# A change to a kernel

A Trainium2 kernel in raw Bass. Each change is traced through the code before it is run; then its result is given, and at the end why.

## The inputs

From the reference program:

~~~python
kernel_name = 'mk_flamingo_gated_d2_seqx_r4_74d05b'
~~~

The reference program's inputs, by name, type and shape:

~~~text
x: float32 [8, 256, 256]
ctx_512: float32 [8, 120, 128]
g_xattn: float32 [2]
g_ffn: float32 [2]
L0_xattn_Wq: float32 [256, 256]
L0_xattn_bq: float32 [256]
L0_xattn_Wk: float32 [128, 256]
L0_xattn_bk: float32 [256]
L0_xattn_Wv: float32 [128, 256]
L0_xattn_bv: float32 [256]
L0_ffn_gate_w: float32 [12, 256]
L0_ffn_expert_bias: float32 [12]
L0_ffn_w1: float32 [8, 512, 256]
L0_ffn_w2: float32 [8, 256, 512]
L1_xattn_Wq: float32 [256, 256]
L1_xattn_bq: float32 [256]
L1_xattn_Wk: float32 [128, 256]
L1_xattn_bk: float32 [256]
L1_xattn_Wv: float32 [128, 256]
L1_xattn_bv: float32 [256]
L1_xattn_Wo: float32 [256, 256]
L1_xattn_bo: float32 [256]
L1_ffn_weight: float32 [256, 256]
L1_ffn_bias: float32 [256]
~~~

## The kernel

This version passes the check below. Parts that the changes do not touch are left out, as marked.

~~~python
import itertools
from contextlib import ExitStack
import concourse.bass as bass
import numpy as np
from concourse import mybir
ALU = mybir.AluOpType
ACT = mybir.ActivationFunctionType
AX = mybir.AxisListType.X
F32, F32R, BF16, F16, I32 = (mybir.dt.float32, mybir.dt.float32r, mybir.dt.bfloat16, mybir.dt.float16,
                             mybir.dt.int32)
P = 128
B, S, D = 8, 256, 256
LK = 120
U = S // P
TILES = B * U
C = D // P
E_ALL, E_FFN, FF = 12, 8, 512
FC = FF // P
WE = C * FF + FC * D
CHUNK = 512
CHUNKS = E_FFN * WE // CHUNK
LOADS = 8
PER_LOAD = CHUNKS // LOADS
BLOCKS = 2 * TILES + E_FFN - 1
PAIRS = (BLOCKS + 1) // 2
HEADS, DK = 16, 16
NB = 4
HG = HEADS // NB
EPS = 1e-5
# ... lines 30 to 35 stand in the diff
    def mark(self, ins):
        ins.then_inc(self.sem, 1)
        self.n = self.n + 1
        self.seen += 1
    def settle(self):
        self.eng.wait_ge(self.sem, self.n)
# ... lines 42 to 52 left out
def build(nc, x, ctxT, wq0T, wk0, wv0, bq0, bk0, bv0, gateT, gbias, wmoe, wq1, wk1, wv1, wo1,
          bq1, bk1, bv1, bo1, wfT, bf, gains, c_ident, c_tri, c_count, c_token, c_head, out):
    ctx = ExitStack()
    with ctx:
        HB = B // 2 * LK
        def sb(name, shape, dt=F32, stack=ctx):
            return stack.enter_context(nc.sbuf_tensor(name, shape, dt))
# ... lines 60 to 62 left out
        bank = [two[i // 2][:, i % 2 * 512:i % 2 * 512 + 512] for i in range(8)]
        xn_d = nc.dram_tensor("xn_d", [B * S, D], F32).ap()
        y_d = nc.dram_tensor("y_d", [BLOCKS * P, D], F32).ap()
        x_sb = sb("x_sb", [P, TILES * D])
# ... lines 67 to 69 left out
        gain = sb("gain", [P, 4])
        ones = sb("ones", [2, P])
        half = sb("half", [P, U])
        cw = sb("cw", [P, 2 * TILES])
        cz = sb("cz", [P, TILES])
        pos_i = sb("pos_i", [P, 2 * TILES], I32)
        slot_i = sb("slot_i", [P, BLOCKS], I32)
        blk_i = sb("blk_i", [P, PAIRS], I32)
# ... lines 78 to 88 left out
        kmask = sb("kmask", [P, 2])
        wo1_sb = sb("wo1_sb", [P, C, D])
        bq1_sb = sb("bq1_sb", [P, C])
# ... lines 92 to 97 stand in the diff
        bqk = sb("bqk", [1, B * LK], F32, kv)
        kv.close()
        kt1 = sb("kt1", [P, C * B * LK])
# ... lines 101 to 105 left out
        wh = sb("wh", [P, E_FFN * WE], F32R, moe)
        wl = sb("wl", [P, E_FFN * WE], F32R, moe)
        con = ExitStack()
        ctxT_sb = sb("ctxT_sb", [P, B * LK], F32, con)
        wk1_sb = sb("wk1_sb", [P, D], F32, con)
        wv1_sb = sb("wv1_sb", [P, D], F32, con)
        bv1_sb = sb("bv1_sb", [P, D], F32, con)
# ... lines 113 to 119 stand in the diff
        wq0_sb = sb("wq0_sb", [P, C, D], F32, att)
        wk0_sb = sb("wk0_sb", [P, D], F32, att)
        wv0_sb = sb("wv0_sb", [P, D], F32, att)
# ... lines 123 to 126 left out
        gbias_sb = sb("gbias_sb", [P, U * E_ALL], F32, att)
# ... lines 128 to 138 left out
        rt = ExitStack()
        V3 = [P, TILES, E_ALL]
        eq = sb("eq", V3, F32, rt)
        cand = sb("cand", V3, F32, rt)
        left = sb("left", V3, F32, rt)
# ... lines 144 to 170 stand in the diff
        rt.close()
        con.close()
# ... lines 173 to 178 left out
        gh = sb("gh", [P, 2, FF], F32R, ex_)
# ... lines 180 to 183 left out
        wfe = sb("wfe", [P, C * D], I32, ex_)
        ex_.close()
        moe.close()
        xn_sb = sb("xn_sb", [P, TILES * D])
# ... lines 188 to 223 left out
        ye = sb("ye", [P, 2, 2 * D], I32)
# ... lines 225 to 233 left out
        def sems(names):
            return [sem(name) for name in names.split()]
        (ctx_in, x0_in, x_in, x_late_in, gate_in, con_in, wq_in, wv_in, cst_in, wf_in, bf_in, l1_in) = sems(
            "ctx_in x0_in x_in x_late_in gate_in con_in wq_in wv_in cst_in wf_in bf_in l1_in")
        (set_up, gain_ok, act_tick, dve_tick, pool_tick, dve_own, pool_own) = sems(
            "set_up gain_ok act_tick dve_tick pool_tick dve_own pool_own")
        p1_mm, p1_act = sems("p1_mm p1_act")
        (kt_done, kt_ok, kq_done, kq_ok, bqk_ok, v0_done, v0_ok) = sems(
            "kt_done kt_ok kq_done kq_ok bqk_ok v0_done v0_ok")
        (xq_ready, xT_done, xT_copied, scores_done, max_done, exp_done, probT_done, probT_copied, pv_done, x1_done,
         xq1_ready, xT1_done, xT1_copied, logit_done, logit_kept, var0_ok, rstd0_ok, var1_ok, rstd1_ok) = sems(
            "xq_ready xT_done xT_copied scores_done max_done exp_done probT_done probT_copied pv_done x1_done "
# ... lines 246 to 253 stand in the diff
         sel_ok, s_done, max_ok, nmx_ok, nt_done, nmT_ok, st_done, e_ok, pv_done2, vT_ok, w_done, o_ok, ot_done, oT_ok,
         bo_ok, wo_done, x3_ok, var3_ok, rstd3_ok, xc3_ok, xn3_ok, amax_ok) = sems(
# ... lines 256 to 258 left out
        (red_ok, red_done, scale_ok, scale2_ok, one2_ok, bfn_ok, wf8_ok, yq_ok, ym_ok, ye_ok, yt_ok, y8_ok, y8_done, y8T_ok, acc_done,
         zf_ok, of_ok) = sems(
            "red_ok red_done scale_ok scale2_ok one2_ok bfn_ok wf8_ok yq_ok ym_ok ye_ok yt_ok y8_ok y8_done y8T_ok acc_done zf_ok "
# ... lines 262 to 269 left out
        def live(i, k, n):
            return not isinstance(i, int) or 0 <= 2 * i + k + n < BLOCKS
# ... lines 272 to 284 left out
        IN_CTX, IN_CON, IN_CST = 16 * 3, 16 * 4, 16 * 6
        block = ctx.enter_context(nc.Block())
        P1 = [("kt1", m, h) for m in range(C) for h in range(2)] + [("v1", b, 0) for b in range(B)]
# ... lines 288 to 295 stand in the diff
            x4 = x_sb[:].rearrange("p (b n) -> p b n", b=B)
            sp.dma_start(ctxT_sb[:], ctxT).then_inc(ctx_in, 16)
# ... lines 298 to 300 left out
            sp.dma_start(gate_sb[:, :, 0:E_ALL], gateT).then_inc(gate_in, 16)
# ... lines 302 to 304 left out
            for m in range(LOADS):
                c = cols(m, PER_LOAD * CHUNK)
                sp.dma_start(wl[:, c].bitcast(F32), wmoe[:, c]).then_inc(chunk_in[m], 16)
                if m == 0:
                    for dst, src in late:
                        sp.dma_start(dst, src).then_inc(con_in, 16)
            sp.dma_start(wf_sb[:], wfT).then_inc(wf_in, 16)
# ... lines 312 to 318 left out
            for dst, src in ((wq1_sb, wq1), (bq1_sb, bq1), (wo1_sb, wo1)):
                sp.dma_start(dst[:], src).then_inc(l1_in, 16)
# ... lines 321 to 339 left out
            sp.wait_ge(y_done, BLOCKS)
# ... lines 341 to 348 left out
        def _(pool):
# ... lines 350 to 352 left out
            pool.dma_start(count[:], c_count).then_inc(cst_in, 16)
            pool.dma_start(token[:], c_token).then_inc(cst_in, 16)
# ... lines 355 to 359 left out
            pool.memset(gate_sb[:, :, E_ALL:GATES], 0.0)
            pool.memset(ones[:], 1.0).then_inc(set_up, 1)
            pool.wait_ge(set_up, 1)
            own = Chain(pool, pool_own, pool_tick)
            def root(b, rstd_t, var_t, less_t, out_sem):
                own.mark(pool.tensor_tensor(rstd_t[:, b, :], var_t[:, b, :], half[:], ALU.pow))
                own.settle()
                pool.tensor_tensor(less_t[:, b, :], less_t[:, b, :], rstd_t[:, b, :], ALU.mult).then_inc(out_sem, 1)
            def root0(b):
                pool.wait_ge(var0_ok, b + 1)
                root(b, rstd0, var0, less0, rstd0_ok)
            def root1(b):
                pool.wait_ge(var1_ok, b + 1)
                root(b, rstd1, var1, less1, rstd1_ok)
            def low(j):
                pool.wait_ge(split_h, j + 1)
                c = cols(j, CHUNK)
                pool.tensor_tensor(wl[:, c], wl[:, c].bitcast(F32), wh[:, c], ALU.subtract).then_inc(split_l, 1)
            pieces = iter(j for j in range(CHUNKS) if j not in VECTOR_LOW)
            def low_next(t, k):
# ... lines 380 to 396 stand in the diff
                pool.indirect_dma_start(xg[:, n % 2, :], None, xn_d, bass.IndirectOffsetOnAxis(
                    ap=slot_i[:, n:n + 1], axis=0)).then_inc(gathered[n % 2], 16)
            for n in range(BLOCKS):
                gather(n)
            def fetch(b, u):
                wait(pool, x2_ok, 2 * (b - 2) + u + 1)
                for k in range(2):
                    t = (2 * b + u) + k * TILES
# ... lines 405 to 412 left out
            def split_keys(b):
                wait(pool, know_ok, b)
                own.mark(pool.tensor_copy(kpart[:, 0].bitcast(F32R), kt1[:, cols(b, C * LK)]))
                own.settle()
                pool.tensor_tensor(kpart[:, 1], kt1[:, cols(b, C * LK)], kpart[:, 0], ALU.subtract).then_inc(kp_ok, 1)
# ... lines 418 to 421 left out
            pool.wait_ge(y_done, BLOCKS)
# ... lines 423 to 426 left out
            for k in range(2):
                pool.wait_ge(y_stored[k], 16 * ((BLOCKS + 1 - k) // 2))
# ... lines 429 to 440 left out
            def scaled_up(b):
                wait(pool, ye_ok, b - 1)
                pool.tensor_scalar(ym[:, b % 2, :], xn_sb[:, cols(b, U * D)], red[:, 12:13], None,
                                   ALU.mult).then_inc(ym_ok, 1)
# ... lines 445 to 448 left out
        def _(act):
            for dst, src in ((wk0_sb, wk0), (bk0_sb, bk0)):
                act.dma_start(dst[:], src).then_inc(ctx_in, 16)
            for dst, src in ((wq0_sb, wq0T), (bq0_sb, bq0)):
                act.dma_start(dst[:], src).then_inc(wq_in, 16)
# ... lines 454 to 456 left out
            nc.scalar.activation(gain[:], gains_sb[:], ACT.Tanh).then_inc(gain_ok, 1)
# ... lines 458 to 465 left out
            def copy_xT(b):
                act.wait_ge(xT_done, b + 1)
                wait(act, scores_done, b - 1)
                nc.scalar.activation(xT[:, b % 2, :], bank[7][:], ACT.Copy).then_inc(xT_copied, 1)
# ... lines 470 to 476 left out
            def copy_probT(b):
                act.wait_ge(probT_done, b + 1)
                wait(act, pv_done, b)
                nc.scalar.activation(probT[:], bank[0][0:LK, 0:S], ACT.Copy).then_inc(probT_copied, 1)
            def norm0(b):
                act.wait_ge(rstd0_ok, b + 1)
                wait(act, xT_done, b - 1)
                for u in range(U):
                    ins = nc.scalar.activation(xq[:, b % 2, u * D:(u + 1) * D], x_sb[:, cols(2 * b + u, D)], ACT.Identity,
                                               scale=rstd0[:, b, u:u + 1], bias=less0[:, b, u:u + 1])
                ins.then_inc(xq_ready, 1)
            def norm1(b):
# ... lines 489 to 491 left out
                for u in range(U):
                    ins = nc.scalar.activation(xq1[:, b % 2, u * D:(u + 1) * D], x_sb[:, cols(2 * b + u, D)], ACT.Identity,
                                               scale=rstd1[:, b, u:u + 1], bias=less1[:, b, u:u + 1])
                ins.then_inc(xq1_ready, 1)
            def high(j):
                act.wait_ge(chunk_in[j // PER_LOAD], 16)
                c = cols(j, CHUNK)
                nc.scalar.activation(wh[:, c], wl[:, c].bitcast(F32), ACT.Copy).then_inc(split_h, 1)
            pieces = iter(range(CHUNKS))
            def high_next(t, k):
                if t >= HIGH_FROM[k]:
                    for j in itertools.islice(pieces, 1):
# ... lines 504 to 518 left out
                high_next(t, 3)
                if 0 <= t - 1 < B:
                    copy_xT(t - 1)
# ... lines 522 to 528 stand in the diff
                act.wait_ge(p1_mm, n + 1)
                if what == "kt1":
                    half_of = kt1[:].rearrange("p (b c k) -> p b c k", b=B, c=C)[:, h * B // 2:(h + 1) * B // 2, m, :]
# ... lines 532 to 534 left out
                else:
                    nc.scalar.activation(v1[:, m * D:(m + 1) * D], p1_bank(n)[0:LK, 0:D], ACT.Copy).then_inc(p1_act, 1)
            act.wait_ge(dif_ok, 1)
            nc.scalar.activation(ex[:], dif[:], ACT.Exp).then_inc(ex_ok, 1)
            def xh_of(i, k):
                wait(act, xgT_done, 2 * i + k + 1)
                wait(act, h_done, 2 * i + k - 1)
                nc.scalar.activation(xh[:, k, :], bank[k][:, 0:D], ACT.Copy).then_inc(xh_ok, 1)
            def th_of(i, k):
                wait(act, h_done, 2 * i + k + 1)
                wait(act, gate_ok, 2 * i + k)
                nc.scalar.activation(th[:], bank[2 + k][:], ACT.Tanh, scale=0.5).then_inc(th_ok, 1)
            def gh_of(i, k):
                wait(act, g_done, 2 * i + k + 1)
                wait(act, y_done, 2 * i + k - 1)
                nc.scalar.activation(gh[:, k, :], bank[4 + k][:], ACT.Copy).then_inc(gh_ok, 1)
            def keep_y(i, k):
                wait(act, y_done, 2 * i + k + 1)
                wait(act, y_stored[k], 16 * i)
                nc.scalar.activation(y_sb[:, k, :], bank[6 + k][:, 0:D], ACT.Copy).then_inc(y_kept, 1)
            def slot(i, k):
                if live(i, k, 0):
                    keep_y(i, k)
                if live(i, k, 4):
                    xh_of(*ahead_of(i, k, 4))
                if live(i, k, 3):
                    th_of(*ahead_of(i, k, 3))
                if live(i, k, 2):
                    gh_of(*ahead_of(i, k, 2))
            def pair(i):
                slot(i, 0)
                slot(i, 1)
# ... lines 567 to 579 left out
            def norm2(b):
                act.wait_ge(rstd2_ok, b + 1)
                act.wait_ge(xc2_ok, b + 1)
                for u in range(U):
                    ins = nc.scalar.activation(xq2[:, b % 2, u, :], xq2[:, b % 2, u, :], ACT.Copy,
                                               scale=rstd2[:, b % 2, u:u + 1])
                ins.then_inc(xn2_ok, 1)
            def copy_xT2(b):
                act.wait_ge(xt_done, b + 1)
                wait(act, q_done, b)
                nc.scalar.activation(xT2[:].rearrange("p c s -> p (c s)"), bank[0][:], ACT.Copy).then_inc(xt_ok, 1)
# ... lines 591 to 604 left out
            def copy_max(b):
                act.wait_ge(nt_done, b + 1)
                wait(act, st_done, 2 * b)
                nc.scalar.activation(nmT[:], bank[1][:, 0:S], ACT.Copy).then_inc(nmT_ok, 1)
# ... lines 609 to 612 left out
            def copy_values(b, r):
                act.wait_ge(pv_done2, 4 * b + 2 * r + 2)
                wait(act, w_done, 2 * (b - 1) + r + 1)
                nc.scalar.activation(vT[:, r, :], bank[r][:], ACT.Copy).then_inc(vT_ok, 1)
            def copy_oT(b):
                act.wait_ge(ot_done, 2 * b + 2)
                wait(act, wo_done, b)
                nc.scalar.activation(oT[:].rearrange("p c s -> p (c s)"), bank[1][:], ACT.Copy).then_inc(oT_ok, 1)
# ... lines 621 to 634 left out
            nc.scalar.activation(one2[:], ones[:], ACT.Copy).then_inc(one2_ok, 1)
# ... lines 636 to 661 left out
            def scaled(b):
                wait(act, yt_ok, b - 2)
                nc.scalar.activation(yq[:, b % 3, :], xn_sb[:, cols(b, U * D)], ACT.Copy,
                                     scale=red[:, 6:7]).then_inc(yq_ok, 1)
            def copy_y8T(b):
                act.wait_ge(y8_done, b + 1)
                wait(act, acc_done, b - 1)
                nc.scalar.activation(y8T[:, b % 2, :], bank[2 + b % 2][:].bitcast(BF16)[:, 0:C * S],
                                     ACT.Copy).then_inc(y8T_ok, 1)
            def rescale(b):
                act.wait_ge(acc_done, b + 1)
                wait(act, of_ok, b - 1)
                nc.scalar.activation(zf[:, b % 2, :], bank[4 + b % 4][:], ACT.Copy, scale=red[:, 13:14]).then_inc(zf_ok, 1)
# ... lines 675 to 684 left out
        def _(dve):
            own = Chain(dve, dve_own, dve_tick)
            def norm_stats(b, stat_t, mean_t, less_t, var_t, out_sem):
# ... lines 688 to 696 left out
                dve.tensor_reduce(var_t[:, b, :], mean_t[:, b, :, 1:3], AX, ALU.add).then_inc(out_sem, 1)
# ... lines 698 to 708 left out
            def copy_v0(b):
                dve.wait_ge(v0_done, b + 1)
                dve.scalar_tensor_tensor(v0[:, b, 0:D], bank[4][0:LK, 0:D], gain[0:LK, 0:1], bv0g[0:LK, :], ALU.mult,
                                         ALU.add).then_inc(v0_ok, 1)
# ... lines 713 to 717 left out
            def add_x1(b):
# ... lines 719 to 722 left out
                for u in range(U):
                    ins = dve.scalar_tensor_tensor(tile_of(b, u), at[:, u, 0:D], rsum[:, u:u + 1], tile_of(b, u), ALU.mult,
                                                   ALU.add)
# ... lines 726 to 733 left out
            def low(j):
                dve.wait_ge(split_h, j + 1)
                c = cols(j, CHUNK)
                dve.tensor_tensor(wl[:, c], wl[:, c].bitcast(F32), wh[:, c], ALU.subtract).then_inc(split_d, 1)
            def logits_of(b):
                dve.wait_ge(logit_done, b + 1)
                dve.tensor_tensor(logit[:, cols(b, U * E_ALL)].rearrange("p (u e) -> p u e", u=U),
                                  bank[5][:, 0:U * GATES].rearrange("p (u e) -> p u e", u=U)[:, :, 0:E_ALL],
                                  gbias_sb[:].rearrange("p (u e) -> p u e", u=U), ALU.add).then_inc(logit_kept, 1)
            dve.wait_ge(set_up, 1)
            def then(ins):
                own.mark(ins)
                own.settle()
            def wide(ap, n):
                return ap.unsqueeze(2).to_broadcast([P, ap.shape[1], n])
# ... lines 749 to 768 stand in the diff
                if 0 <= t - 3 < B:
                    copy_bqk(t - 3)
                if t == 3:
                    dve.wait_ge(wv_in, 32)
                    dve.wait_ge(gain_ok, 1)
                    own.mark(dve.tensor_tensor(bv0g[:], bv0_sb[:], gain[:, 0:1].to_broadcast([P, D]), ALU.mult))
                    own.settle()
                    dve.wait_ge(cst_in, IN_CST)
                    dve.tensor_tensor(before[:], over(count[:, 0:E_FFN], E_FFN), wide(count[:, 0:E_FFN], E_FFN),
                                      ALU.is_lt)
                if 0 <= t - 3 < B:
                    copy_v0(t - 3)
                if 0 <= t - 4 < B:
# ... lines 782 to 789 stand in the diff
                    dve.wait_ge(gate_in, 32)
# ... lines 791 to 797 stand in the diff
                    copy_kq(t - 2)
# ... lines 799 to 807 stand in the diff
            dve.tensor_scalar(prod[:, :, :, E_FFN], valid[:], -1.0, -float(FAR), ALU.add, ALU.mult)
            for k in range(2):
# ... lines 810 to 842 stand in the diff
            for k, n in enumerate((1, 3, 4)):
                ins = dve.scalar_tensor_tensor(blk_i[:] if k == 2 else blks[:, k, :], blk[:, n:n + BLOCKS:2],
                                               float(E_FFN ** (k + 1)), blks[:, k - 1, :] if k else blk[:, 0:BLOCKS:2],
                                               ALU.mult, ALU.add)
# ... lines 847 to 869 stand in the diff
            def gate_of(i, k):
                wait(dve, th_ok, 2 * i + k + 1)
                wait(dve, g_done, 2 * i + k - 1)
                dve.scalar_tensor_tensor(gate[:, k, :], th[:], 1.0, bank[2 + k][:], ALU.add, ALU.mult).then_inc(gate_ok, 1)
            def gl_of(i, k):
                wait(dve, gh_ok, 2 * i + k + 1)
                dve.tensor_tensor(gl[:, k, :], bank[4 + k][:], gh[:, k, :], ALU.subtract).then_inc(gl_ok, 1)
            def slot(i, k):
                if live(i, k, 4):
                    xl_of(*ahead_of(i, k, 4))
                if live(i, k, 3):
                    gate_of(*ahead_of(i, k, 3))
                if live(i, k, 2):
                    gl_of(*ahead_of(i, k, 2))
            def pair(i):
                slot(i, 0)
                slot(i, 1)
            def pair_xz(i):
                for k in range(2):
                    slot(i, k)
                    if k == 0:
                        wait_apart(dve, xz_in, 16 * i, dve_tick)
                    t = 2 * i + (k - 2)
# ... lines 893 to 900 stand in the diff
                pair(i)
            for i in range(PAIRS - 3, PAIRS):
                pair(i)
            def combine(b, u):
                t = cols(2 * b + u, D)
                dve.wait_ge(y_here[b % 2][u], 32 * (b // 2 + 1))
                for k in range(2):
                    ins = dve.scalar_tensor_tensor(x_sb[:, t], yg[:, b % 2, u, k, :],
                                                   cw[:, cols((2 * b + u) + k * TILES, 1)], x_sb[:, t], ALU.mult, ALU.add)
# ... lines 910 to 915 left out
            def spread(stat_t, mean_t, var_t, less_t, out_sem):
# ... lines 917 to 919 left out
                dve.tensor_scalar(less_t, mean_t[:, :, 0], -1.0, None, ALU.mult)
                dve.tensor_scalar(var_t, mean_t[:, :, 1], EPS, None, ALU.add).then_inc(out_sem, 1)
# ... lines 922 to 931 left out
            def maxima(b, u, p):
                dve.wait_ge(s_done, 2 * b + u + 1)
                src = ring(ring_of_scores(b, u) + p)[:].rearrange("p (j n) -> p j n", j=2)[:, :, 0:HG * LK]
                dve.tensor_reduce(nm[:, u, 2 * HG * p:2 * HG * (p + 1)].rearrange("p (j h) -> p j h", j=2),
                                  src.rearrange("p j (h k) -> p j h k", k=LK), AX, ALU.max, negate=True).then_inc(max_ok, 1)
            def split_max(b):
# ... lines 938 to 940 left out
                src = nm[:].rearrange("p u (j i) -> p (u j) i", i=HG)
                then(dve.tensor_copy(at[:, :, 0:2 * HG:2].bitcast(F32R), src))
                dve.tensor_tensor(at[:, :, 1:2 * HG:2], src, at[:, :, 0:2 * HG:2], ALU.subtract).then_inc(nmx_ok, 1)
            def divide(b, r):
# ... lines 945 to 948 left out
                dve.tensor_tensor(att_o[:, r].rearrange("p u (h d) -> p (u h) d", d=DK), at[:, :, 0:DK],
                                  wide(rsum2[:, r, :], DK), ALU.mult).then_inc(o_ok, 1)
            def add_attention(b):
# ... lines 952 to 954 left out
                dve.scalar_tensor_tensor(x_sb[:, t], bank[1][:], gain[:, 2:3], x_sb[:, t], ALU.mult,
                                         ALU.add).then_inc(x3_ok, 1)
# ... lines 957 to 963 left out
            def largest_of(b):
                dve.wait_ge(xn3_ok, b + 1)
                dve.tensor_reduce(amx[:, b:b + 1], xn_sb[:, cols(b, U * D)], AX, ALU.max,
                                  apply_absolute_value=True).then_inc(amax_ok, 1)
            def quantise_wf():
# ... lines 969 to 972 left out
                dve.scalar_tensor_tensor(wf8[:], wfe[:].bitcast(F32), LEAST, wf_sb[:], ALU.max,
                                         ALU.subtract).then_inc(wf8_ok, 1)
            quantise_wf()
            dve.wait_ge(l1_in, 16 * 4)
            dve.wait_ge(y_done, BLOCKS)
# ... lines 978 to 981 left out
            dve.scalar_tensor_tensor(bo2[:], boh[:].bitcast(F32), ident[0:2, 1:2], bon[:], ALU.mult,
                                     ALU.subtract).then_inc(bo_ok, 1)
# ... lines 984 to 986 left out
            dve.tensor_copy(sel[:], wide(own_head[:], LK)).then_inc(sel_ok, 1)
# ... lines 988 to 1014 left out
            dve.tensor_reduce(red[:, 0:1], amx[:], AX, ALU.max, apply_absolute_value=True).then_inc(red_ok, 1)
# ... lines 1016 to 1021 left out
            dve.tensor_scalar(ym[:, 0, :], xn_sb[:, 0:U * D], red[:, 12:13], None, ALU.mult).then_inc(ym_ok, 1)
            then(dve.reciprocal(red[:, 8:9], red[:, 6:7]))
            dve.tensor_scalar(red[:, 13:14], red[:, 8:9], red[:, 9:10], None, ALU.mult).then_inc(scale2_ok, 1)
# ... lines 1025 to 1029 left out
            def push(b):
# ... lines 1031 to 1033 left out
                dve.scalar_tensor_tensor(yt[:, b % 2, :], ye[:, b % 2, :].bitcast(F32), LEAST, yq[:, b % 3, :], ALU.max,
                                         ALU.add).then_inc(yt_ok, 1)
            def pull(b):
                dve.wait_ge(yt_ok, b + 1)
                wait(dve, y8_done, b - 1)
                dve.scalar_tensor_tensor(y8[:, b % 2, :], ye[:, b % 2, :].bitcast(F32), LEAST, yt[:, b % 2, :], ALU.max,
                                         ALU.subtract).then_inc(y8_ok, 1)
            def add_ffn(b):
                dve.wait_ge(zf_ok, b + 1)
                wait(dve, stored[b % 4], 16 * (b // 4))
                dve.scalar_tensor_tensor(of[:, b % 4, :], zf[:, b % 2, :], gain[:, 3:4], x_sb[:, cols(b, U * D)],
                                         ALU.mult, ALU.add).then_inc(of_ok, 1)
# ... lines 1046 to 1052 left out
            dve.scalar_tensor_tensor(bfn[:], bfh[:].bitcast(F32), ident[0:2, 1:2], bfp[:], ALU.mult,
                                     ALU.subtract).then_inc(bfn_ok, 1)
# ... lines 1055 to 1065 left out
        def _(pe):
# ... lines 1067 to 1133 left out
            def gate_of(b):
                pe.wait_ge(xT1_copied, b + 1)
                wait(pe, logit_kept, b)
# ... lines 1137 to 1143 left out
            def products1(lo, hi):
                for n, (what, m, h) in list(enumerate(P1))[lo:hi]:
                    wait(pe, p1_act, n - 3)
                    if what == "kt1":
                        ins = pe.matmul(p1_bank(n)[:, 0:HB], wk1_sb[:, m * P:(m + 1) * P], ctxT_sb[:, h * HB:(h + 1) * HB],
                                        start=True, stop=True)
                    else:
                        pe.matmul(p1_bank(n)[0:LK, 0:D], ctxT_sb[:, m * LK:(m + 1) * LK], wv1_sb[:], start=True, stop=False)
                        ins = pe.matmul(p1_bank(n)[0:LK, 0:D], ones[0:1, 0:LK], bv1_sb[0:1, :], start=False, stop=True)
                    ins.then_inc(p1_mm, 1)
            for t in range(B + 9):
                if 0 <= t - 5 < B:
# ... lines 1156 to 1161 stand in the diff
                    pe.wait_ge(cst_in, IN_CST)
                    pe.wait_ge(set_up, 1)
# ... lines 1164 to 1176 left out
                    keys0(t)
                if 0 <= t - 3 < B:
# ... lines 1179 to 1189 stand in the diff
            for n in range(1, TILES + 1):
# ... lines 1191 to 1212 stand in the diff
            def y_of(i, k, e):
                wait(pe, gl_ok, 2 * i + k + 1)
# ... lines 1215 to 1260 left out
            def pair(i):
                e = experts(i)
                for k in range(2):
                    if live(i, k, 0):
                        y_of(i, k, e[k])
                    mix(i, k, e[2 + k])
# ... lines 1267 to 1367 left out
            pe.wait_ge(y_kept, BLOCKS)
# ... lines 1369 to 1462 left out
~~~

## The check

Each version is built for the chip and then run in the instruction-level simulator with its race detector on. The run must end, and the outputs must be finite and agree with the reference within bounds. A version can fail by a data race, a semaphore race, a deadlock, NaN or inf, wrong values, a read of memory that it has not written, or a refusal by the build. The simulator fills memory that was never written with NaN and refuses most reads of bytes that still belong to an earlier tile.

## Change 1, to the kernel above

~~~diff
--- before.py
+++ after.py
@@ -30,6 +30,7 @@
 GATES = 32
 FP8_MAX = 448.0
 EXPONENT, HALF_BIT, LEAST = 0x7F800000, 0x00400000, 1.5 * 2.0 ** 14
+BLOCK_UP, HALF_BLOCK = 1.5 * 2.0 ** 23 * P, (P - 1) / 2
 class Chain:
     def __init__(self, eng, sem, tick):
         self.eng, self.sem, self.tick, self.n, self.seen = eng, sem, tick, 0, 0
@@ -92,6 +93,11 @@
         wf_sb = sb("wf_sb", [P, C * D])
         red = sb("red", [P, 16])
         wf8 = sb("wf8", [P, C * D], BF16)
+        dif = sb("dif", [P, TILES])
+        ex = sb("ex", [P, TILES])
+        wgt = sb("wgt", [P, 2, TILES])
+        valid = sb("valid", [P, 2, TILES])
+        wval = sb("wval", [P, 2, TILES])
         kv = ExitStack()
         kq = sb("kq", [P, B * C * LK], F32, kv)
         v0 = sb("v0", [LK, B, D + 1], F32, kv)
@@ -113,7 +119,6 @@
         tri = sb("tri", [P, 2 * P], BF16, con)
         count = sb("count", [P, P], F32, con)
         before = sb("before", [P, E_FFN, E_FFN], F32, con)
-        count16 = sb("count16", [P, P], F16, con)
         token = sb("token", [P, 2 * TILES], F32, con)
         logit = sb("logit", [P, TILES * E_ALL], F32, con)
         att = ExitStack()
@@ -144,27 +149,22 @@
         hot = sb("hot", [P, 2, TILES, E_ALL], F32, rt)
         top = sb("top", [P, 2, TILES], F32, rt)
         pick = sb("pick", [P, TILES], F32, rt)
-        dif = sb("dif", [P, TILES], F32, rt)
-        ex = sb("ex", [P, TILES], F32, rt)
-        wgt = sb("wgt", [P, 2, TILES], F32, rt)
-        valid = sb("valid", [P, 2, TILES], F32, rt)
-        wval = sb("wval", [P, 2, TILES], F32, rt)
         pairs = sb("pairs", [P, TILES + 1, E_FFN], BF16, rt)
-        cnt_i = sb("cnt_i", [P, E_FFN], I32, rt)
-        nb_i = sb("nb_i", [P, E_FFN], I32, rt)
-        nb = sb("nb", [P, E_FFN], F32, rt)
+        rows_up = sb("rows_up", [P, E_FFN], F32, rt)
         ahead = sb("ahead", [P, E_FFN, E_FFN], F32, rt)
         first = sb("first", [P, E_FFN], F32, rt)
         place = sb("place", [P, TILES, E_FFN], F32, rt)
         prod = sb("prod", [P, 2, TILES, E_FFN + 1], F32, rt)
         pos = sb("pos", [P, 2 * TILES], F32, rt)
-        place_i = sb("place_i", [P, 2 * TILES], I32, rt)
-        row_i = sb("row_i", [P, 2 * TILES], I32, rt)
-        col_i = sb("col_i", [P, 2 * TILES], I32, rt)
-        row = sb("row", [P, 2 * TILES], F32, rt)
-        col = sb("col", [P, 2 * TILES], F32, rt)
-        onerow = sb("onerow", [P, 2, 8, P], F16, rt)
-        tokcol = sb("tokcol", [P, 2 * TILES, BLOCKS], F16, rt)
+        up = sb("up", [P, 2 * TILES], F32, rt)
+        row = sb("row", [P, TILES, 2], F16, rt)
+        col = sb("col", [P, TILES, 2], F16, rt)
+        token16 = sb("token16", [P, TILES, 2], F16, rt)
+        rows_are = sb("rows_are", [P, P, 2], F16, rt)
+        cols_are = sb("cols_are", [P, BLOCKS, 2], F16, rt)
+        onerow = sb("onerow", [P, 2, 4, P, 2], F16, rt)
+        onecol = sb("onecol", [P, TILES, BLOCKS, 2], F16, rt)
+        tokcol = sb("tokcol", [P, TILES, BLOCKS, 2], F16, rt)
         cmp = sb("cmp", [P, BLOCKS + 4, E_FFN - 1], F32, rt)
         blk = sb("blk", [P, BLOCKS + 4], F32, rt)
         blks = sb("blks", [P, 2, PAIRS], F32, rt)
@@ -246,8 +246,8 @@
             "xq1_ready xT1_done xT1_copied logit_done logit_kept var0_ok rstd0_ok var1_ok rstd1_ok")
         xn_stored = [sem(f"xn_stored{k}") for k in range(2)]
         split_h, split_l, split_d = sems("split_h split_l split_d")
-        (pairs_ok, rank_done, dif_ok, ex_ok, onerow_ok, onerow_used, slots_done, slots_kept, blocks_kept, count16_ok) = sems(
-            "pairs_ok rank_done dif_ok ex_ok onerow_ok onerow_used slots_done slots_kept blocks_kept count16_ok")
+        (pairs_ok, rank_done, dif_ok, ex_ok, onerow_ok, onerow_used, slots_done, slots_kept, blocks_kept, iota_ok) = sems(
+            "pairs_ok rank_done dif_ok ex_ok onerow_ok onerow_used slots_done slots_kept blocks_kept iota_ok")
         (xz_in, xz_used, xgT_done, xh_ok, xl_ok, h_done, th_ok, gate_ok, g_done, gh_ok, gl_ok, y_done, y_kept) = sems(
             "xz_in xz_used xgT_done xh_ok xl_ok h_done th_ok gate_ok g_done gh_ok gl_ok y_done y_kept")
         (x2_ok, st2_ok, var2_ok, rstd2_ok, xc2_ok, xn2_ok, xt_done, xt_ok, q_done, q_ok, ql_ok, kp_ok, know_ok, v_ok,
@@ -288,8 +288,9 @@
         def p1_bank(n):
             return bank[(0, 1, 6, 7)[n % 4]]
         HIGH_FROM, LOW_FROM = (8, 2, 2, 2), (4, 4, 9, 3)
-        EARLY, FAR = TILES - 2 * U, 64 * P
-        VECTOR_LOW, VECTOR_FROM = (18, 22, 24, 26), 9
+        FAR = 64 * P
+        VECTOR_LOW, VECTOR_FROM = (7, 10, 13, 16), 5
+        LOW_LATE = {B: 3, B + 1: 4, B + 2: 3, B + 3: 2, B + 4: CHUNKS}
         @block.sync
         def _(sp):
             xv = x.rearrange("(b p u) n -> p b (u n)", p=P, u=U)
@@ -380,17 +381,18 @@
                 if t >= LOW_FROM[k]:
                     for j in itertools.islice(pieces, 1):
                         low(j)
-            for t in range(B + 9):
+            for t in range(B):
                 low_next(t, 0)
                 low_next(t, 1)
-                if t < B:
-                    root0(t)
+                root0(t)
                 low_next(t, 2)
                 low_next(t, 3)
-                if 0 <= t - 5 < B:
+                if 0 <= t - 5:
                     root1(t - 5)
-            for j in pieces:
-                low(j)
+            for t in range(B, B + 5):
+                root1(t - 5)
+                for j in itertools.islice(pieces, LOW_LATE[t]):
+                    low(j)
             pool.wait_ge(slots_kept, 1)
             def gather(n):
                 wait(pool, xgT_done, n - 1)
@@ -522,7 +524,10 @@
             for j in pieces:
                 high(j)
             nc.scalar.activation(identb[:], ident[:], ACT.Copy)
-            nc.scalar.activation(count16[:], count[:], ACT.Copy).then_inc(count16_ok, 1)
+            nc.scalar.activation(rows_are[:], count[:].unsqueeze(2).to_broadcast([P, P, 2]), ACT.Copy, scale=-1.0)
+            nc.scalar.activation(cols_are[:], count[:, 0:BLOCKS].unsqueeze(2).to_broadcast([P, BLOCKS, 2]), ACT.Copy,
+                                 scale=float(P))
+            nc.scalar.activation(token16[:].rearrange("p t k -> p (t k)"), token[:], ACT.Copy).then_inc(iota_ok, 1)
             act.wait_ge(con_in, IN_CON)
             act.wait_ge(pv_done, B)
             for n, (what, m, h) in enumerate(P1):
@@ -749,20 +754,11 @@
             def over(ap, n):
                 return ap.unsqueeze(1).to_broadcast([P, n, ap.shape[1]])
             lg = logit[:].rearrange("p (t e) -> p t e", e=E_ALL)
-            def choose(k, src, i, n):
-                then(dve.tensor_tensor(eq[:, i:n], src, wide(top[:, k, i:n], E_ALL), ALU.is_equal))
-                then(dve.scalar_tensor_tensor(cand[:, i:n], eq[:, i:n], -64.0, over(count[:, 0:E_ALL], n - i), ALU.mult,
-                                              ALU.add))
-                then(dve.tensor_reduce(pick[:, i:n], cand[:, i:n], AX, ALU.min))
-                then(dve.tensor_tensor(hot[:, k, i:n], cand[:, i:n], wide(pick[:, i:n], E_ALL), ALU.is_equal))
-            def best(i, n):
-                dve.wait_ge(logit_kept, n // U)
-                then(dve.tensor_reduce(top[:, 0, i:n], lg[:, i:n], AX, ALU.max))
-                choose(0, lg[:, i:n], i, n)
-                then(dve.scalar_tensor_tensor(left[:, i:n], hot[:, 0, i:n], -3.0e38, lg[:, i:n], ALU.mult, ALU.add))
-                then(dve.tensor_reduce(top[:, 1, i:n], left[:, i:n], AX, ALU.max))
-            def second(i, n):
-                choose(1, left[:, i:n], i, n)
+            def choose(k, src):
+                then(dve.tensor_tensor(eq[:], src, wide(top[:, k], E_ALL), ALU.is_equal))
+                then(dve.scalar_tensor_tensor(cand[:], eq[:], -64.0, over(count[:, 0:E_ALL], TILES), ALU.mult, ALU.add))
+                then(dve.tensor_reduce(pick[:], cand[:], AX, ALU.min))
+                then(dve.tensor_tensor(hot[:, k], cand[:], wide(pick[:], E_ALL), ALU.is_equal))
             for t in range(B + 9):
                 if t < B:
                     stats0(t)
@@ -782,8 +778,6 @@
                     max0_of(t - 4)
                 if 0 <= t - 8 < B:
                     copy_xT1(t - 8)
-                if t == B + 7:
-                    best(0, EARLY)
                 if 0 <= t - 5 < B:
                     add_x1(t - 5)
                 if t == 9:
@@ -791,7 +785,8 @@
                 if 0 <= t - 9 < B:
                     logits_of(t - 9)
                 if t == B + 7:
-                    second(0, EARLY)
+                    dve.wait_ge(wf_in, 16)
+                    dve.tensor_reduce(red[:, 1:2], wf_sb[:], AX, ALU.max, apply_absolute_value=True).then_inc(red_ok, 1)
                 if 0 <= t - 5 < B:
                     stats1(t - 5)
                 if 0 <= t - 2 < B:
@@ -799,9 +794,13 @@
                 if 0 <= t - VECTOR_FROM < len(VECTOR_LOW):
                     low(VECTOR_LOW[t - VECTOR_FROM])
             dve.memset(pairs[:, TILES, :], 0.0)
-            best(EARLY, TILES)
+            dve.wait_ge(logit_kept, B)
+            then(dve.tensor_reduce(top[:, 0], lg, AX, ALU.max))
+            choose(0, lg)
+            then(dve.scalar_tensor_tensor(left[:], hot[:, 0], -3.0e38, lg, ALU.mult, ALU.add))
+            then(dve.tensor_reduce(top[:, 1], left[:], AX, ALU.max))
             dve.tensor_tensor(dif[:], top[:, 1, :], top[:, 0, :], ALU.subtract).then_inc(dif_ok, 1)
-            second(EARLY, TILES)
+            choose(1, left[:])
             dve.tensor_tensor(pairs[:, 0:TILES], hot[:, 0, :, 0:E_FFN], hot[:, 1, :, 0:E_FFN], ALU.add).then_inc(pairs_ok, 1)
             then(dve.tensor_reduce(valid[:].rearrange("p k t -> p (k t)"),
                                    hot[:].rearrange("p k t e -> p (k t) e")[:, :, 0:E_FFN], AX, ALU.add))
@@ -810,33 +809,30 @@
                 dve.wait_ge(xn_stored[k], 16 * (B // 2))
             dve.wait_ge(rank_done, 1)
             ranks = bank[2][:, 0:P].rearrange("p (t e) -> p t e", e=E_FFN)
-            then(dve.tensor_scalar(cnt_i[:], bank[2][:, P:P + E_FFN], P - 1.0, None, ALU.add))
-            then(dve.tensor_scalar(nb_i[:], cnt_i[:], 7, None, ALU.arith_shift_right))
-            then(dve.tensor_copy(nb[:], nb_i[:]))
-            then(dve.tensor_tensor(ahead[:], before[:], over(nb[:], E_FFN), ALU.mult))
+            then(dve.tensor_scalar(rows_up[:], bank[2][:, P:P + E_FFN], HALF_BLOCK, BLOCK_UP, ALU.add, ALU.add))
+            then(dve.scalar_tensor_tensor(ahead[:], over(rows_up[:], E_FFN), -BLOCK_UP, before[:], ALU.add, ALU.mult))
             then(dve.tensor_reduce(first[:], ahead[:], AX, ALU.add))
-            then(dve.scalar_tensor_tensor(place[:], over(first[:], TILES), float(P), ranks, ALU.mult, ALU.add))
+            then(dve.tensor_tensor(place[:], over(first[:], TILES), ranks, ALU.add))
             then(dve.tensor_tensor(prod[:, :, :, 0:E_FFN], hot[:, :, :, 0:E_FFN],
                                    place[:].unsqueeze(1).to_broadcast([P, 2, TILES, E_FFN]), ALU.mult))
             then(dve.tensor_reduce(pos[:], prod[:].rearrange("p k t e -> p (k t) e"), AX, ALU.add))
-            then(dve.tensor_copy(place_i[:], pos[:]))
-            dve.tensor_scalar(row_i[:], place_i[:], P - 1, None, ALU.bitwise_and)
-            then(dve.tensor_scalar(col_i[:], place_i[:], 7, None, ALU.arith_shift_right))
-            dve.tensor_copy(row[:], row_i[:])
-            then(dve.tensor_copy(col[:], col_i[:]))
-            dve.wait_ge(count16_ok, 1)
+            then(dve.tensor_scalar(up[:], pos[:], -HALF_BLOCK, BLOCK_UP, ALU.add, ALU.add))
+            dve.tensor_scalar(col[:].rearrange("p t k -> p (t k)"), up[:], -BLOCK_UP, None, ALU.add)
+            then(dve.scalar_tensor_tensor(row[:].rearrange("p t k -> p (t k)"), up[:], -BLOCK_UP, pos[:], ALU.add,
+                                          ALU.subtract))
+            def by_two(ap, n, m):
+                return ap.unsqueeze(2).to_broadcast([P, n, m, 2])
+            dve.wait_ge(iota_ok, 1)
+            then(dve.tensor_tensor(onecol[:], cols_are[:].unsqueeze(1).to_broadcast([P, TILES, BLOCKS, 2]),
+                                   by_two(col[:], TILES, BLOCKS), ALU.is_equal))
+            then(dve.tensor_tensor(tokcol[:], onecol[:], by_two(token16[:], TILES, BLOCKS), ALU.mult))
             for n in range(4):
-                for t in range(8 * n, 8 * n + 8):
-                    dve.tensor_scalar(tokcol[:, t, :], count16[:, 0:BLOCKS], col[:, t:t + 1], token[:, t:t + 1],
-                                      ALU.is_equal, ALU.mult)
                 wait(dve, onerow_used, n - 1)
-                for m in range(8):
-                    ins = dve.tensor_scalar(onerow[:, n % 2, m, :], count16[:], row[:, 8 * n + m:8 * n + m + 1], None,
-                                            ALU.is_equal)
-                ins.then_inc(onerow_ok, 1)
+                dve.tensor_tensor(onerow[:, n % 2], rows_are[:].unsqueeze(1).to_broadcast([P, 4, P, 2]),
+                                  by_two(row[:, 4 * n:4 * n + 4], 4, P), ALU.is_equal).then_inc(onerow_ok, 1)
             dve.tensor_scalar(pos_i[:], pos[:], float(BLOCKS * P - 1), None, ALU.min)
-            then(dve.tensor_tensor(cmp[:], over(first[:, 1:E_FFN], BLOCKS + 4), wide(count[:, 0:BLOCKS + 4], E_FFN - 1),
-                                   ALU.is_le))
+            then(dve.scalar_tensor_tensor(cmp[:], over(first[:, 1:E_FFN], BLOCKS + 4), 1.0 / P,
+                                          wide(count[:, 0:BLOCKS + 4], E_FFN - 1), ALU.mult, ALU.is_le))
             dve.wait_ge(slots_done, 1)
             dve.tensor_copy(slot_i[:], bank[3][:, 0:BLOCKS]).then_inc(slots_kept, 1)
             then(dve.tensor_reduce(blk[:], cmp[:], AX, ALU.add))
@@ -847,23 +843,24 @@
                 if k < 2:
                     then(ins)
             ins.then_inc(blocks_kept, 1)
-            dve.wait_ge(wf_in, 16)
-            dve.tensor_reduce(red[:, 1:2], wf_sb[:], AX, ALU.max, apply_absolute_value=True).then_inc(red_ok, 1)
-            dve.wait_ge(ex_ok, 1)
-            then(dve.tensor_scalar(dif[:], ex[:], 1.0, None, ALU.add))
-            then(dve.reciprocal(wgt[:, 0, :], dif[:]))
-            then(dve.tensor_tensor(wgt[:, 1, :], wgt[:, 0, :], ex[:], ALU.mult))
-            then(dve.tensor_tensor(wval[:], wgt[:], valid[:], ALU.mult))
-            then(dve.tensor_scalar(cw[:], wval[:].rearrange("p k t -> p (k t)"), gain[:, 1:2], 0.5, ALU.mult, ALU.mult))
-            then(dve.tensor_tensor(wgt[:], wgt[:], wval[:], ALU.subtract))
-            then(dve.tensor_tensor(cz[:], wgt[:, 0, :], wgt[:, 1, :], ALU.add))
-            then(dve.tensor_scalar(cz[:], cz[:], gain[:, 1:2], None, ALU.mult))
             dve.wait_ge(red_done, 1)
-            then(dve.tensor_reduce(red[:, 3:4], bank[4][:, 0:P], AX, ALU.max))
-            then(dve.tensor_scalar(red[:, 3:4], red[:, 3:4], 1e-12, None, ALU.max))
-            then(dve.reciprocal(red[:, 5:6], red[:, 3:4]))
-            then(dve.tensor_scalar(red[:, 7:8], red[:, 5:6], FP8_MAX, FP8_MAX, ALU.mult, ALU.min))
-            then(dve.reciprocal(red[:, 9:10], red[:, 7:8]))
+            own.mark(dve.tensor_reduce(red[:, 3:4], bank[4][:, 0:P], AX, ALU.max))
+            def weights():
+                dve.wait_ge(ex_ok, 1)
+                then(dve.tensor_scalar(dif[:], ex[:], 1.0, None, ALU.add))
+                then(dve.reciprocal(wgt[:, 0, :], dif[:]))
+                then(dve.tensor_tensor(wgt[:, 1, :], wgt[:, 0, :], ex[:], ALU.mult))
+                then(dve.tensor_tensor(wval[:], wgt[:], valid[:], ALU.mult))
+                then(dve.tensor_scalar(cw[:], wval[:].rearrange("p k t -> p (k t)"), gain[:, 1:2], 0.5, ALU.mult, ALU.mult))
+                then(dve.tensor_tensor(wgt[:], wgt[:], wval[:], ALU.subtract))
+                then(dve.tensor_tensor(cz[:], wgt[:, 0, :], wgt[:, 1, :], ALU.add))
+                then(dve.tensor_scalar(cz[:], cz[:], gain[:, 1:2], None, ALU.mult))
+            def scale_of_wf():
+                own.settle()
+                then(dve.tensor_scalar(red[:, 3:4], red[:, 3:4], 1e-12, None, ALU.max))
+                then(dve.reciprocal(red[:, 5:6], red[:, 3:4]))
+                then(dve.tensor_scalar(red[:, 7:8], red[:, 5:6], FP8_MAX, FP8_MAX, ALU.mult, ALU.min))
+                then(dve.reciprocal(red[:, 9:10], red[:, 7:8]))
             def xl_of(i, k):
                 wait(dve, xh_ok, 2 * i + k + 1)
                 dve.tensor_tensor(xl[:, k, :], bank[k][:, 0:D], xh[:, k, :], ALU.subtract).then_inc(xl_ok, 1)
@@ -893,8 +890,12 @@
                     ins = dve.scalar_tensor_tensor(x_sb[:, cols(t, D)], xz[:, k * D:(k + 1) * D], cz[:, cols(t, 1)],
                                                    x_sb[:, cols(t, D)], ALU.mult, ALU.add)
                 ins.then_inc(xz_used, 1)
-            for i in range(-2, 1):
-                pair(i)
+            slot(-2, 0)
+            scale_of_wf()
+            slot(-2, 1)
+            weights()
+            pair(-1)
+            pair(0)
             with dve.Fori(1, B + 1) as i:
                 pair_xz(i)
             with dve.Fori(B + 1, PAIRS - 3) as i:
@@ -1156,6 +1157,9 @@
                     attend(t - 5)
                 if t == 9:
                     pe.wait_ge(gate_in, 32)
+                if t == B + 5:
+                    pe.wait_ge(con_in, IN_CON)
+                    products1(0, 1)
                 if 0 <= t - 9 < B:
                     gate_of(t - 9)
                 if t == 2:
@@ -1179,11 +1183,11 @@
                     scores0(t - 3)
                 if 0 <= t - 7 < B:
                     transpose_x1(t - 7)
-            pe.wait_ge(con_in, IN_CON)
-            products1(0, 4)
             def whole(c, n, b):
                 pe.wait_ge(red_ok, n)
                 pe.transpose(bank[b][:, 0:P], red[:, c:c + 1].to_broadcast([P, P]), ident[:]).then_inc(red_done, 1)
+            whole(1, 1, 4)
+            products1(1, 6)
             pe.wait_ge(pairs_ok, 1)
             pm, W = pairs[:].rearrange("p t e -> p (t e)"), P + E_FFN
             pe.matmul(bank[2][:, 0:W], tri[:, 0:P], pm, start=True, stop=False, skip_group_check=True)
@@ -1191,22 +1195,19 @@
                 ins = pe.matmul(bank[2][:, n * E_FFN:W], tri[:, P:2 * P], pm[:, 0:W - n * E_FFN], start=False,
                                 stop=n == TILES, skip_group_check=True)
             ins.then_inc(rank_done, 1)
-            products1(4, 8)
+            products1(6, 10)
             for n in range(4):
                 pe.wait_ge(onerow_ok, n + 1)
                 for m in range(8):
-                    ins = pe.matmul(bank[3][:, 0:BLOCKS], onerow[:, n % 2, m, :], tokcol[:, 8 * n + m, :],
-                                    start=(n == m == 0), stop=(n == 3 and m == 7))
+                    ins = pe.matmul(bank[3][:, 0:BLOCKS], onerow[:, n % 2, m // 2, :, m % 2],
+                                    tokcol[:, 4 * n + m // 2, :, m % 2], start=(n == m == 0), stop=(n == 3 and m == 7))
                 ins.then_inc(onerow_used if n < 3 else slots_done, 1)
-                if n in (0, 2):
-                    products1(8 + n // 2, 9 + n // 2)
             products1(10, len(P1))
             pe.wait_ge(split_l, CHUNKS - len(VECTOR_LOW))
             pe.wait_ge(split_d, len(VECTOR_LOW))
             pe.wait_ge(blocks_kept, 1)
             pe.wait_ge(slots_kept, 1)
             pe.wait_ge(p1_act, len(P1))
-            whole(1, 1, 4)
             def experts(i):
                 e = pe.value_load(blk_i[0:1, cols(i, 1)], min_val=0, max_val=E_FFN ** 4 - 1)
                 return [e // E_FFN ** k % E_FFN * WE for k in range(4)]
~~~

### Trace

1. The hunks, in order.
   - Constants `BLOCK_UP` = 1.5·2^30 and `HALF_BLOCK` = 63.5.
   - `dif, ex, wgt, valid, wval` move to the permanent stack.
   - `count16` leaves `con`.
   - The `rt` list changes: `rows_up, up, row, col, token16, rows_are, cols_are, onerow, onecol, tokcol`.
   - `count16_ok` becomes `iota_ok`.
   - `VECTOR_LOW`, `VECTOR_FROM` and `LOW_LATE` change, with the GpSimd loop.
   - ScalarE writes `rows_are, cols_are, token16`.
   - VectorE: one-shot `choose`, an early `red[:, 1:2]` reduce, float rounding for shifts, wide one-hot compares, deferred `weights` and `scale_of_wf`.
   - PE: `products1` regrouped, `whole(1, 1, 4)` earlier, new matmul indices.

2. Does `rows_up` equal ceil(cnt/128)·128? In [2^30, 2^31) the fp32 spacing is 128.
   - cnt 0 gives 63.5 → 0; cnt 1 gives 64.5 → 128; cnt 128 gives 191.5 → 128; cnt 129 gives 192.5 → 256. The half offset leaves no tie.
   - `ahead` = (rows_up − BLOCK_UP)·before, so `first` is in rows. `place` = first + ranks then matches, with one PSUM input.
   - `cmp` scales by 1/128, which is exact.

3. Is `up` floor(pos/128)·128?
   - pos 0: −63.5 → 0; pos 127: 63.5 → 0; pos 128: 64.5 → 128.
   - `row` = (up − BLOCK_UP) − pos = −(pos mod 128), matching `rows_are` = −count. The case −0 against +0 compares equal as floats.
   - `col` reaches 38·128 = 4864, or 8192 for an unused pair; both are exact in F16. 8192 matches no column. Tokens up to 2047 are exact in F16.

4. Indices. `pos` has 32 columns, and flat column j goes to (j//2, j%2) in `row`, `col` and `token16` alike.
   - n=0, m=0 takes `onerow[:, 0, 0, :, 0]` with `tokcol[:, 0, :, 0]`, column 0.
   - n=2, m=5 takes t=10, k=1, column 21.
   - n=3, m=7 takes t=15, k=1, column 31.
   - The patterns are [P,4,128,2] and [P,16,39,2], three free dims, as wide as the `prod` multiply. F16 stationary with step 2 stays inside the row.

5. VectorE ordering. `col` is written without a mark, then `row` is marked and settled. The later completion follows the earlier one on this strict FIFO engine. `tokcol` settles before the first `onerow_ok`. `onerow` slot n%2 is rewritten at n=2 after `onerow_used` ≥ 1 and at n=3 after ≥ 2. That closes.

6. GpSimd count: WE = 2048, CHUNKS = 32, 28 pieces for GpSimd.
   - Loop t=0..7 issues 1 + 4·3 = 13, ending at j=15. The late trips issue 3, 4, 3, 2 and the last 3, total 28.
   - root1 gets b=0,1,2 and then 3..7.

7. Could those waits form a cycle?
   - At t=7 j=15 needs `split_h` ≥ 16 before `root1(2)`. ScalarE issues three highs a trip from t=2: 15 after t=6, 18 after t=7.
   - VectorE `low(7)` at t=5 needs 8 (9 after t=4). `low(10)` at t=6 needs 11 (12 after t=5). `low(13)` at t=7 needs 14 (15 after t=6). `low(16)` at t=8 needs 17 (18 after t=7).
   - GpSimd t=8 needs 20 before `root1(4)`; ScalarE has 22 after its t=8.
   - The ScalarE trip for `norm1` is left out. A lag of one trip leaves no cycle.

8. Early `red`: VectorE waits `wf_in` at t=15. The SP load of `wf_sb` follows the chunk loads, and no printed wait before it depends on VectorE. `whole` waits `red_ok` ≥ 1, which also follows `copy_v0(7)` on VectorE, the printed reader of bank 4. Products use banks 0, 1, 6 and 7. The next bank 4 writer is the g stage, which follows `gate_ok`; `gate_of(0, 0)` comes after the reduce of `bank[4]` on VectorE. Closed for printed users.

9. `products1(0, 1)` at t=13 writes bank 0. The last probT there is b=7, consumed by `attend(7)` at t=12 after its copy. It has no `p1_act` wait.
   - `products1(1, 6)` needs `p1_act` ≥ 2 at most; ScalarE reaches its P1 loop on `con_in` and `pv_done`, both met by then.
   - Banks 1, 6 and 7 are first rewritten after `red_ok`, behind `copy_xT1(7)`.
   - `products1(6, 10)` needs ≥ 6, and 10, 11 need ≥ 8. ScalarE `ex` comes after twelve copies, and VectorE wants it only in `weights`. No cycle.

10. Deferred weights. `slot(-2, 0)` runs `xl_of(0, 0)`, which writes memory that may reuse `rt`. `weights` then reads `ex, wgt, valid, wval, dif`, all now permanent. `red` and `cw, cz` are permanent too. `own.settle()` covers the marked reduce of `red[:, 3:4]`. `cz` is ready before `pair_xz(1)` and `cw` before `combine`.

11. The new ScalarE writes: `count16` stood in `con`, while `rows_are` stands in `rt`, over `att` bytes. The writes precede `act.wait_ge(pv_done, B)`. Which `att` tensor is under them?
   - By sizes alone, `rt` offset: 4032 + 272 + 32 + 256 + 32 + 512 + 1152 + 128 + 128 + 64 + 64 = 6672 for `token16`, 6736 for `rows_are`, ending at 7404 with `cols_are`.
   - In `att`, the weights take 4096, followed by small biases, `bv0_sb`, the gate weights and `gbias_sb`.
   - If `bq0_sb` and `bk0_sb` are small, `gbias_sb` ends near 5500, below 6672. What follows is in left-out lines.
   - Buffers of the first attention are dead, since `norm1(7)` waits on `rstd1_ok`, which follows `add_x1(7)`. Of what follows `gbias_sb`, only `xq1`, its transposed copy or late statistics would still be live. The printed lines put none of them there.

12. `xg` is filled after `slots_kept` while VectorE still reads `cmp` and writes `blk`. `cmp` moves from about 23.6 KB to 25.6 KB past the start of `con`. The place of `xg` is left out, so no overlap can be shown. The growth of 512 permanent bytes and 2 KB of `rt` is small beside the later scratch.

13. ScalarE reads `token` as well as `count`. Both loads raise `cst_in`, and the full count of six is the wait used elsewhere. The ScalarE wait itself is left out.

14. Weighing: arithmetic, indices, counts and semaphores all close. The riskiest access is the ScalarE write of `rows_are` over former `att` bytes. It is partly closed by `act.wait_ge(rstd...)` through `norm1(7)`; a data race there is the leading alternative, with the `xg` overlap second. The forecast is a pass.

Verdict before the run: it passes the check (chance of passing: 69 in 100).

### Result

The version passed the check. It also gave the right result on a Trainium2 chip.

## Why change 1 passed

A near version failed with a data race:

~~~text
RaceCondition: Single-core race (core 0)
WRITE(gh) without proper synchronization with prior op READ(dif) which is DVE instruction #223, but this WRITE is only synchronized with DVE instructions through #221.
Prior Instruction I-1945 : DVE Reciprocal wait:S[dve_own]>=73 out=[dt.float32@wgt_set:[[32, 128], [1, 16]]] in=[dt.float32@dif_set:[[16, 128], [1, 16]]]  update:S[dve_own]++1
Current Instruction I-972 : ACT Activation wait:S[g_done]>=1 out=[dt.float32r@gh_set:[[1024, 128], [1, 512]]] in=[dt.float32@two2_set:[[1024, 128], [1, 512]], 0, 1, 0] func=ActivationFunctionType.Copy  update:S[gh_ok]++1
~~~

From that version to this one:

~~~diff
--- before.py
+++ after.py
@@ -31,5 +31,5 @@
 FP8_MAX = 448.0
 EXPONENT, HALF_BIT, LEAST = 0x7F800000, 0x00400000, 1.5 * 2.0 ** 14
-BLOCK_UP, HALF_BLOCK = 2.0 ** 23 * P, (P - 1) / 2
+BLOCK_UP, HALF_BLOCK = 1.5 * 2.0 ** 23 * P, (P - 1) / 2
 class Chain:
     def __init__(self, eng, sem, tick):
@@ -94,4 +94,9 @@
         red = sb("red", [P, 16])
         wf8 = sb("wf8", [P, C * D], BF16)
+        dif = sb("dif", [P, TILES])
+        ex = sb("ex", [P, TILES])
+        wgt = sb("wgt", [P, 2, TILES])
+        valid = sb("valid", [P, 2, TILES])
+        wval = sb("wval", [P, 2, TILES])
         kv = ExitStack()
         kq = sb("kq", [P, B * C * LK], F32, kv)
@@ -145,9 +150,4 @@
         top = sb("top", [P, 2, TILES], F32, rt)
         pick = sb("pick", [P, TILES], F32, rt)
-        dif = sb("dif", [P, TILES], F32, rt)
-        ex = sb("ex", [P, TILES], F32, rt)
-        wgt = sb("wgt", [P, 2, TILES], F32, rt)
-        valid = sb("valid", [P, 2, TILES], F32, rt)
-        wval = sb("wval", [P, 2, TILES], F32, rt)
         pairs = sb("pairs", [P, TILES + 1, E_FFN], BF16, rt)
         rows_up = sb("rows_up", [P, E_FFN], F32, rt)
~~~

The change moves `weights()` behind `slot(-2, 0)`, `scale_of_wf()` and `slot(-2, 1)`. The second slot runs `gate_of(0, 0)`, whose `gate_ok` lets the expert pipeline go on: PE raises `g_done`, and ScalarE then writes `gh` after waiting only for `g_done`. VectorE may still be inside `weights()`, and nothing orders the two.

What keeps this right is `dif = sb("dif", [P, TILES])` with its four companions `ex`, `wgt`, `valid` and `wval`, all on the permanent stack. `gh`, allocated after `rt.close()` and `con.close()`, then cannot take their bytes.

The near version kept the five on `rt`, as in `dif = sb("dif", [P, TILES], F32, rt)`. Its message shows the result: `dve.reciprocal(wgt[:, 0, :], dif[:])`, DVE #223, reads `dif` while the ScalarE write of `gh` is ordered only through DVE #221. That #221 is `gate_of(0, 0)` is likely; the message does not name it. The rule, that reused bytes need an order between last read and next write, comes from the message and the code.

The other differing line, the factor 1.5 in `BLOCK_UP`, has no part in this race. It keeps sums just below the constant at spacing 128, where 2^30 − 63.5 would round to 2^30 − 64 (not run alone).

The trace in hindsight. The forecast was right. Step 10 decided it: it saw that `weights` now reads after pipeline work has begun and closed this with "all now permanent". It named only `xl_of(0, 0)` as the possible overwriter; the message shows `gh` on ScalarE, released by the later `gate_of(0, 0)`.

Recounted: 28 GpSimd pieces, 13 by t=7, and, by sizes alone, `rows_are` at offset 6736 and `cmp` moving from 23568 to 25580 bytes.

Step 11 rests on guessed `att` sizes and on the waits of `norm1`, which are left out, as is the line that step 14 cites. Steps 12 and 13 leave `xg`'s place and ScalarE's `cst_in` wait open. The pass settles these for the simulator: no race was reported there.

To carry over. When a computation is moved behind the instruction that releases a later pipeline, list every scratch tensor it still reads, and check that no buffer the released engines write can share those bytes, or that a wait orders them.
